# A change to a kernel

A Trainium2 kernel in raw Bass. Each change is traced through the code before it is run; then its result is given, and at the end why.

## The inputs

From the reference program:

~~~python
kernel_name = 'mk_adaln_d2_jaxref_r8_c8bb19'
~~~

The reference program's inputs, by name, type and shape:

~~~text
L0_attn_x: float32 [8, 512, 128]
L0_attn_w_qkv: float32 [128, 384]
L0_attn_w_proj: float32 [128, 128]
L0_attn_b_proj: float32 [128]
L0_ffn_gate_w: float32 [8, 128]
L0_ffn_expert_gate: float32 [8, 352, 128]
L0_ffn_expert_up: float32 [8, 352, 128]
L0_ffn_expert_down: float32 [8, 128, 352]
L0_ffn_shared_gate: float32 [352, 128]
L0_ffn_shared_up: float32 [352, 128]
L0_ffn_shared_down: float32 [128, 352]
L0_c: float32 [8, 128]
L0_wmod: float32 [128, 768]
L1_attn_w_qkv: float32 [128, 384]
L1_attn_w_proj: float32 [128, 128]
L1_attn_q_gamma: float32 [8]
L1_attn_q_beta: float32 [8]
L1_attn_k_gamma: float32 [8]
L1_attn_k_beta: float32 [8]
L1_ffn_wqkv: float32 [2, 128, 1536]
L1_ffn_q_scale: float32 [2, 64]
L1_ffn_k_scale: float32 [2, 64]
L1_ffn_wo: float32 [2, 512, 128]
L1_ffn_ln_g: float32 [2, 128]
L1_ffn_ln_b: float32 [2, 128]
L1_ffn_w1: float32 [2, 128, 682]
L1_ffn_b1: float32 [2, 682]
L1_ffn_w2: float32 [2, 341, 128]
L1_ffn_b2: float32 [2, 128]
L1_c: float32 [8, 128]
L1_wmod: float32 [128, 768]
~~~

## The kernel

This version passes the check below. Parts that the changes do not touch are left out, as marked.

~~~python
import numpy as np
import concourse.bass as bass
from concourse import mybir
from contextlib import ExitStack
F32 = mybir.dt.float32
BF16 = mybir.dt.bfloat16
U32 = mybir.dt.uint32
ALU = mybir.AluOpType
ACT = mybir.ActivationFunctionType
AX = mybir.AxisListType
B, S, C = 8, 512, 128
SLOTS = 2
NT = S // 128
H, DH = 16, 8
GRP = 4
NG = H // GRP
E, HID = 8, 352
CH = [128, 128, 96]
LH, LD, WIN = 8, 64, 64
# ... lines 20 to 24 left out
KR = TERMS * DH
MR = KR + 3
HALF = 64
RING = 8
TURN = (2, 3, 0, 1)
def columns(sizes):
    at, out = 0, {}
    for name, n in sizes:
        out[name] = (at, at + n)
# ... lines 34 to 44 stand in the diff
           ("w1", 2 * GH), ("w2", 3 * 128)]
VEC_SIZES = [("bproj", 1), ("qg", 1), ("qb", 1), ("kg", 1), ("kb", 1)] + [
    (f"{n}{d}", w) for d in range(DEPTH)
    for n, w in (("qs", 1), ("qsr", 1), ("ks", 1), ("ksr", 1), ("lg", 1), ("lb", 1), ("b1", 6), ("b2", 1))]
FFN_SIZES = [(f"{n}{d}", w) for d in range(DEPTH) for n, w in FFN_ONE]
CC, NC_ = columns(CONST_SIZES)
AC, NA_ = columns(ATT_SIZES)
MC, NM_ = columns(MOE_SIZES)
FC, NF_ = columns(FFN_SIZES)
VC, NV_ = columns(VEC_SIZES)
SC, NS_ = columns(SEL_SIZES)
def constants():
    t = {}
    t["ident"] = np.eye(128)
    t["center"] = np.eye(128) - 1.0 / 128
    blk = np.kron(np.ones((DH, DH)), np.eye(H)) / DH
    t["center8"] = np.eye(128) - blk
# ... lines 62 to 71 stand in the diff
    inv = (f4(1.0) / f4(10000.0) ** (np.arange(0, DH, 2, dtype=f4) / f4(DH))).astype(f4)
    fr = tok[None, :] * inv[:, None]
    cos, sin = np.cos(fr), np.sin(fr)
    t["cos"] = np.repeat(np.concatenate([cos, cos]), H, axis=0)
    t["sin"] = np.repeat(np.concatenate([-sin, sin]), H, axis=0)
    half = np.arange(0, LD, 2, dtype=f4)
    inv = (f4(1.0) / f4(10000.0) ** (half / f4(LD))).astype(f4)
    fr = tok[None, :] * inv[:, None]
    base = (half + f4(0.4 * LD)) / f4(1.4 * LD)
    scale = base[:, None] ** ((tok - S // 2) / f4(WIN // 2))[None, :]
    cos, sin = np.cos(fr), np.sin(fr)
    two = lambda a, b: np.tile(np.concatenate([a, b]), (2, 1))
    t["xa"] = two(8 * cos * scale, 8 * cos * scale)
    t["xb"] = two(-8 * sin * scale, 8 * sin * scale)
    t["xai"] = two(cos / scale, cos / scale)
# ... lines 87 to 96 stand in the diff
    for f in range(4):
# ... lines 98 to 104 stand in the diff
    i, j = np.arange(128)[:, None], np.arange(192)[None, :] - 64
    out[:, SC["mask"][0]:SC["mask"][1]] = np.where((i < j) | (i > j + WIN), MASKED, 0.0)
    return out
def schedule(only_head):
    head = [("x", 0)] + [(k, 0, 0) for k in ("lc", "ls", "lb")] + [("p", 0, 0, i) for i in range(4)] + \
        [("v", 0, 0), ("s", 0, 0, 0), ("s", 0, 0, 1)]
    start = [("x", 1)] + [(k, 0, 1) for k in ("lc", "ls", "lb")]
    att = [{}, {}]
    att[0].update({(0, 0): [("p", 0, 1, 0), ("p", 0, 1, 1)], (0, 1): [("p", 0, 1, 2), ("p", 0, 1, 3)],
                   (0, 2): [("v", 0, 1)]})
# ... lines 115 to 130 stand in the diff
    for k in range(32):
        moe.setdefault(41 + k // 3, []).append(("a", 1, k // 16, k % 16))
    moe[53] = [("m", 1, 0)]
    def norms(d, u):
        return [("nr", d, u)] + [("nb", d, u, f) for f in range(4)]
    def feed_forward(d, u):
# ... lines 137 to 143 stand in the diff
    f = feed_forward(0, 1)
    lp[1][0] = {0: f[0:1], 1: f[1:2], 2: f[2:3], 3: f[3:4], 4: f[4:6], 5: f[6:7], 6: f[7:9], 7: f[9:11]}
    lw = [{}, {}]
    for d in range(DEPTH):
        lw[d].update(zip(((2, 1), (3, 0), (3, 1), (4, 0), (4, 1)), ([st] for st in norms(d, 1))))
        lw[d].update(zip(((9, 1), (10, 0), (10, 1), (11, 0), (11, 1), (12, 0), (12, 1), (13, 0), (13, 1), (14, 0),
                          (14, 1)), ([st] for st in feed_forward(d, 0))))
    f = feed_forward(1, 1)
    end = [("o", 0), f[0], head[0], f[1], head[1], f[2], head[2], f[3], head[3], f[4], f[5], *head[4:6], f[6],
           *head[6:8], f[7], head[8], head[9], *f[8:10], head[10], f[10], ("o", 1)]
    order = [("one bank", "attention", 0)] + start
    for l in range(2):
# ... lines 156 to 159 left out
        for n in range(2 * NG):
            for t in range(NT):
                steps = att[l].get((n, t), [])
                order += steps[0:1]
                if t == 1 and n + 1 < 2 * NG:
# ... lines 165 to 183 left out
    before = {}
# ... lines 185 to 197 left out
def adaln_kernel(nc, x, consts, sel, ones, att_w, moe_w, ffn_w, vec, cT, wmod, out):
    ctx = ExitStack()
    with ctx:
# ... lines 201 to 203 left out
        def sem(name):
            s = ctx.enter_context(nc.semaphore(name))
            sems.append(s)
            return s
# ... lines 208 to 218 left out
        def K(n):
            return cst[:, CC[n][0]:CC[n][1]]
        def AW(n):
            return aw[:, AC[n][0]:AC[n][1]]
# ... lines 223 to 230 left out
        def SEL(n):
            return selb[:, SC[n][0]:SC[n][1]]
        ident = K("ident")
# ... lines 234 to 239 left out
        XC = [sb(f"XC{u}", [128, S]) for u in range(SLOTS)]
        SQ = [sb(f"SQ{u}", [128, S]) for u in range(SLOTS)]
        ve = sb("ve", [128, SLOTS, NT])
        rs = sb("rs", [128, SLOTS, NT])
        mhalf = sb("mhalf", [128, NT])
        st128 = sb("st128", [128, SLOTS, 128])
# ... lines 246 to 259 left out
        raw = [None, None]
        raw[1] = [part(S) for g in range(NG)]
        raw[0] = [part(S) for g in range(NG)]
# ... lines 263 to 306 left out
        rows = [XC[u][:, :].bitcast(BF16)[:, 0:S] for u in range(SLOTS)]
# ... lines 308 to 316 left out
        s_load = sem("s_load")
        s_pe0 = sem("s_pe0")
        s_act0 = sem("s_act0")
        s_dve0 = sem("s_dve0")
        s_pool0 = sem("s_pool0")
# ... lines 322 to 325 left out
        with nc.Block() as block:
            @block.sync
            def _(sp):
# ... lines 329 to 333 left out
            def _(pool):
# ... lines 335 to 339 left out
            def _(act):
# ... lines 341 to 343 left out
            def _(pe):
# ... lines 345 to 355 left out
            def _(dve):
# ... lines 357 to 369 left out
                for j in (2, 5):
                    g, a, s = m[:, :, j, :], mtmp[:, :, 0, :], mtmp[:, :, 1, :]
                    step(nc.vector.tensor_scalar(a, g, -1.0, None, ALU.mult))
                    step(nc.vector.tensor_tensor(a, a, g, ALU.max))
                    step(nc.vector.tensor_scalar(s, g, 0.0, 2.0, ALU.is_ge, ALU.mult))
                    step(nc.vector.tensor_scalar(s, s, 1.0, None, ALU.subtract))
                    step(nc.vector.tensor_scalar(a, a, 0.25, None, ALU.max))
                    step(nc.vector.tensor_tensor(g, a, s, ALU.mult))
                step(nc.vector.tensor_scalar(m[:, :, 6, :], m[:, :, 2, :], V_("bproj"), None, ALU.mult))
                step(nc.vector.tensor_scalar(m[:, 1, 6, :], m[:, 1, 2, :], 0.0, None, ALU.mult))
        x_in = [sem(f"x_in{u}") for u in range(SLOTS)]; step_mm = sem("step_mm"); step_read = [sem(f"step_read{i}") for i in range(2)]; f_r1 = sem("f_r1")
        mod_ready = sem("mod_ready")
        dve_link = sem("dve_link"); zeroed = sem("zeroed"); sp_first = sem("sp_first"); l_evp = sem("l_evp")
        ln_sq = sem("ln_sq")
        ln_rstd = sem("ln_rstd"); ln_h = sem("ln_h")
        at_sq = sem("at_sq"); at_sd = sem("at_sd")
        at_rs = sem("at_rs")
        sp_hi = sem("sp_hi"); sp_r = sem("sp_r"); sp_pool = sem("sp_pool"); sp_mid = sem("sp_mid"); sp_done = sem("sp_done")
        vaug_one = sem("vaug_one")
        st_wr = [sem(f"st_wr{u}") for u in range(SLOTS)]
        st_rd = [sem(f"st_rd{i}") for i in range(RING)]
# ... lines 391 to 397 stand in the diff
        cb_rd = [sem(f"cb_rd{u}") for u in range(4)]
        hx_ready = sem("hx_ready"); mo_g = sem("mo_g"); mo_u = sem("mo_u"); mo_sl = sem("mo_sl")
        mo_hd = sem("mo_hd"); mo_dn = sem("mo_dn"); x_moe = sem("x_moe")
        sh_ready = [sem(f"sh_ready{u}") for u in range(SLOTS)]; tb_ready = sem("tb_ready")
        f_main = sem("f_main"); f_rot = sem("f_rot"); f_cp = sem("f_cp"); f_sq = sem("f_sq")
        f_t1 = sem("f_t1"); f_t2 = sem("f_t2"); f_tt = sem("f_tt"); f_stat = sem("f_stat")
        f_v = sem("f_v"); f_vc = sem("f_vc"); f_n2 = sem("f_n2"); f_sd = sem("f_sd"); f_rn = sem("f_rn")
        l_s = sem("l_s"); l_nm = sem("l_nm"); l_ex = sem("l_ex"); l_p = sem("l_p")
        l_tr = sem("l_tr"); l_ev = sem("l_ev"); l_pv = sem("l_pv"); l_o = sem("l_o")
        w1_gl = sem("w1_gl")
        x_last = sem("x_last"); o_dma = sem("o_dma")
# ... lines 409 to 416 left out
        NU = SLOTS * NG
# ... lines 418 to 427 left out
        def program(turn, only_head):
            start, att_steps, moe_steps, lp_steps, lw_steps, end_steps, STEP, bank6_steps = schedule(only_head)
            def read(engine, *name):
                _, b, n = STEP[name]
                engine.wait_ge(step_read[b], n + 1)
# ... lines 433 to 440 left out
            with nc.Block() as block:
                @block.sync
                def _(sp):
# ... lines 444 to 468 left out
                    def maximum_rows(l, n):
                        sp.wait_ge(m_spl, l * NU + n + 1)
# ... lines 471 to 479 left out
                    def weights_out(u):
                        read(sp, "c", u)
                        sp.dma_start(scr_c[u, :, :], cbT[u][0:E, :]).then_inc(cb_wr, 16)
# ... lines 483 to 522 left out
                def _(pe):
                    mm = nc.tensor.matmul
                    def to_rows(dst, u, k):
                        src = stp[u][:, :, :, :].rearrange("p t j k -> p (t j k)")
                        d = dst[0:3 * k, :].bitcast(BF16)
                        for t in range(NT):
                            r = nc.tensor.transpose(d[:, t * 128:(t + 1) * 128], src[:, t * 3 * k:(t + 1) * 3 * k], identb)
                        return r
                    def stack_loaded(l, n):
                        pe.wait_ge(st_rd[n], 4 * 16 * (l + 1))
                    def score_operands(n, s):
                        t, hh = divmod(s, GRP)
                        half, pair = divmod(hh, 2)
                        rows_q = slice(HALF * half, HALF * half + KR)
                        return qst[rows_q, n, pair, t * 128:(t + 1) * 128], kst[rows_q, n, pair, :]
                    def step(kind, *a):
                        if kind == "s":
                            return
                        _, b, n = STEP[(kind, *a)]
# ... lines 542 to 548 stand in the diff
                            for t in range(NT):
                                r = nc.tensor.transpose(o[:, cols(t)], xin[u][:, 0, t, :], ident)
                        elif kind == "lc":
                            if a[0] == 0:
                                read(pe, "x", u)
                            elif a[0] < 4:
                                pe.wait_ge(*((x_att, u + 1), (x_moe, u + 1), (x_att, SLOTS + u + 1))[a[0] - 1])
                            else:
                                pe.wait_ge(sh_ready[u], 2 * (a[0] - 4) + 2)
                            r = mm(o[:, :], K("center"), (X if a[0] < 4 else SH)[u][:, :], start=True, stop=True)
                        elif kind == "ls":
                            pe.wait_ge(ln_sq, ln_n(a[0], u) + 1)
                            for t in range(NT):
                                r = mm(o[:, t:t + 1], SQ[u][:, cols(t)], K("inv"), start=True, stop=True)
# ... lines 563 to 570 stand in the diff
                            w = (AW("q0"), AW("qr0"), AW("k0"), AW("kr0"))[i] if l == 0 else wqc[:, i, :]
                            r = mm(o[:, :], w, Hh[u][:, :], start=True, stop=True)
                        elif kind == "v":
                            for t in range(NT):
                                r = mm(o[:, cols(t)], Hh[u][:, cols(t)], AW(f"v{a[0]}"), start=True, stop=True)
                        elif kind == "hs":
                            for i in range(2):
                                pe.wait_ge(at_sq, 2 * u + i + 1)
                                for t in range(NT):
                                    r = mm(o[:, (2 * t + i) * H:(2 * t + i + 1) * H], (SQ[u], G[u])[i][:, cols(t)],
                                           K("blk16"), start=True, stop=True)
                        elif kind == "hr":
                            pe.wait_ge(at_rs, u + 1)
                            r = to_rows(o, u, 2 * H)
                        elif kind == "hb":
                            read(pe, "hr", u)
                            r = mm(o[:, :], SEL("h")[0:6 * H, a[1] * 128:(a[1] + 1) * 128], rows[u][0:6 * H, :],
                                   start=True, stop=True)
                        elif kind == "a":
                            l, n, s = a
                            if s == 0:
                                stack_loaded(l, n)
                            r = mm(o[:, :], *score_operands(n, s), start=True, stop=True)
                        elif kind == "m":
                            l, n = a
                            if l and n < 2:
                                read(pe, "a", l, n, 15)
# ... lines 598 to 621 stand in the diff
                                r = mm(o[:, t * E:(t + 1) * E], Hh[u][:, cols(t)], MW("gate"), start=True, stop=True)
                        elif kind == "c":
                            pe.wait_ge(gt_comb, u + 1)
                            for t in range(NT):
                                r = nc.tensor.transpose(o[0:E, cols(t)], comb[u][:, t, :], ident)
                        elif kind == "nr":
                            pe.wait_ge(f_rn, a[0] * SLOTS + u + 1)
                            r = to_rows(o, u, 16)
                        elif kind == "nb":
                            read(pe, "nr", a[0], u)
                            r = mm(o[:, :], SEL("n")[0:48, a[2] * 128:(a[2] + 1) * 128], rows[u][0:48, :],
                                   start=True, stop=True)
                        elif kind == "wo":
                            pe.wait_ge(l_o, (a[0] * NW + (u + 1) * 8) // 2)
                            for f in range(4):
                                r = mm(o[:, :], FW("wo", a[0])[:, f * 128:(f + 1) * 128], qk[u][:, f, :],
                                       start=(f == 0), stop=(f == 3))
                        elif kind in ("fg", "fa"):
                            d, _, c = a
                            pe.wait_ge(ln_h, ln_n(4 + d, u) + 1)
                            w = (kind == "fg") * GH + 128 * c
# ... lines 643 to 652 left out
                        r.then_inc(step_mm, 1)
                    def attention(l):
                        def score_for_max(n, s):
# ... lines 656 to 660 left out
                            mm(bank[i % 3][:, :], *score_operands(n, s), start=True, stop=True).then_inc(a_mm, 1)
                        def score_minus_max(n, t, k):
# ... lines 663 to 666 left out
                            if t == 0 and k == 0:
                                pe.wait_ge(m_row, 48 * (l * NU + n + 1))
# ... lines 669 to 673 left out
                        def weigh_values(n, t):
                            u, g = divmod(n, NG)
                            v = n * 16 + t * GRP
                            pe.wait_ge(e_done, l * NU * 16 + v + GRP)
                            if t == 0:
# ... lines 679 to 682 left out
                                else:
                                    pe.wait_ge(o_raw, l * NU + n)
# ... lines 685 to 697 left out
                        else:
                            pe.wait_ge(mo_hd, 54)
                            pe.wait_ge(x_moe, SLOTS)
                            pe.wait_ge(step_read[0], bank6_steps["attention", 1])
# ... lines 702 to 721 left out
                    def moe():
# ... lines 723 to 729 left out
                        pe.wait_ge(e_done, NU * 16)
                        pe.wait_ge(o_raw, NU)
                        pe.wait_ge(a_mx, NU * 16)
                        for m, (u, e, c) in enumerate(units):
# ... lines 734 to 741 left out
                            if e and c == 0:
                                pe.wait_ge(hx_ready, u * E + e)
# ... lines 744 to 753 left out
                    def local_layer(d):
                        for u in slots:
                            pe.wait_ge(sh_ready[u], 2 * d + 1)
                            if (d, u) == (0, 0):
                                pe.wait_ge(e_done, 2 * NU * 16)
# ... lines 759 to 823 left out
                        def values(w):
                            u, t, hq = w // 8, w // 2 % 4, w % 2
                            pe.wait_ge(l_ev, d * NW + w + 1)
                            if w == 0:
                                pe.wait_ge(step_read[0], bank6_steps["local", d])
# ... lines 829 to 876 left out
                def _(act):
                    fn = nc.scalar.activation
                    def step(kind, *a):
                        if kind == "s":
                            return split(*a)
                        k, b, _ = STEP[(kind, *a)]
                        o = bank[6 + b]
                        u = a[-1]
                        if kind == "x":
                            act.wait_ge(step_mm, k + 1)
                            fn(X[u][:, :], o[:, :], ACT.Copy).then_inc(step_read[b], 1)
                        elif kind == "lc":
                            act.wait_ge(step_mm, k + 1)
                            fn(SQ[u][:, :], o[:, :], ACT.Square).then_inc(ln_sq, 1)
                            fn(XC[u][:, :], o[:, :], ACT.Copy).then_inc(step_read[b], 1)
                        elif kind == "p" and a[0] == 1:
                            _, u, i = a
                            act.wait_ge(step_mm, k + 1)
                            fn((SQ[u], G[u])[i][:, :], o[:, :], ACT.Square).then_inc(at_sq, 1)
                            fn((qf, kf)[i][u], o[:, :], ACT.Copy).then_inc(step_read[b], 1)
                        elif kind == "v":
                            act.wait_ge(step_mm, k + 1)
                            act.wait_ge(vaug_one, at_n(a[0], u) + 1)
                            fn(vaug[u][:, :, :, 0:DH].rearrange("p t h c -> p (t h) c"),
                               o[:, :].rearrange("p (a c) -> p a c", c=DH), ACT.Copy).then_inc(step_read[b], 1)
# ... lines 902 to 913 stand in the diff
                                .then_inc(step_read[b], 1)
                        elif kind == "g":
                            read(act, "g", u)
                            fn(lg[u], lg[u], ACT.Exp).then_inc(gt_exp, 1)
                        elif kind == "c":
                            act.wait_ge(step_mm, k + 1)
                            fn(cbT[u][0:E, :], o[0:E, :], ACT.Copy).then_inc(step_read[b], 1)
                        elif kind == "fg":
                            d, u, c = a
                            act.wait_ge(step_mm, k + 1)
                            fn(gated[u][c][0:GC[c], :], o[0:GC[c], :], ACT.Identity,
                               bias=V_(f"b1{d}")[0:GC[c], 3 + c:4 + c]).then_inc(step_read[b], 1)
                            if c == 2:
                                for c in range(3):
                                    read(act, "fg", d, u, c)
                                    fn(gated[u][c][0:GC[c], :], gated[u][c][0:GC[c], :], ACT.Gelu).then_inc(w1_gl, 1)
                        elif kind == "o":
                            act.wait_ge(step_mm, k + 1)
                            fn(G[u][:, :], o[:, :], ACT.Copy).then_inc(step_read[b], 1)
                    def split(l, u, only=None):
                        for i in range(2) if only is None else (only,):
                            act.wait_ge(sp_hi, at_n(l, u) * 2 + i + 1)
                            fn(piece(u, i, 0), (qf, kf)[i][u], ACT.Copy).then_inc(sp_first, 1)
                            k = split_n(l, u) * 2 + i
                            act.wait_ge(sp_r, k + 1)
                            fn(piece(u, i, 1), rem[u], ACT.Copy).then_inc(sp_mid, 1)
                    def attention(l):
                        for n in range(NU):
                            for t in range(NT):
                                for hh in range(GRP):
                                    v = l * NU * 16 + n * 16 + t * GRP + hh
                                    act.wait_ge(s_mm, v + 1)
                                    if n * 16 + t * GRP + hh >= PTB:
                                        act.wait_ge(pv_done, (v - PTB) // GRP + 1)
# ... lines 948 to 957 left out
                    def evacuate(l, n):
                        u, g = divmod(n, NG)
                        act.wait_ge(pv_done, (l * NU + n + 1) * NT)
                        fn(raw[u][g], bank[5][:, :], ACT.Copy).then_inc(o_raw, 1)
                    def moe():
                        for m in range(SLOTS * (E + 1) * 3):
# ... lines 964 to 967 left out
                            fn(sl[u][m % 2][0:c, :], bank[2 * (m % 2)][0:c, :], ACT.Silu).then_inc(mo_sl, 1)
                            for st in moe_steps.get(m, []):
                                step(*st)
                    def local_layer(d):
                        for u in slots:
                            for i in range(8):
# ... lines 974 to 977 left out
                                fn(qs[i % 2], bank[2 * (i % 2)][:, :], ACT.Copy).then_inc(f_cp, 1)
# ... lines 979 to 981 left out
                                fn(sqr[i % 3], qs[i % 2], ACT.Square).then_inc(f_sq, 1)
                                if i % 2:
                                    t = i // 2
                                    act.wait_ge(f_v, (d * SLOTS + u) * NT + t + 1)
                                    fn(vv[u][:, t, :], bank[5][:, :], ACT.Copy).then_inc(f_vc, 1)
                                if u and i == 0:
                                    act.wait_ge(f_n2, d * SLOTS + 1)
                                    fn(st128[:, 0, 0:64], st128[:, 0, 0:64], ACT.Sqrt).then_inc(f_sd, 1)
                                for st in lp_steps[d][u].get(i, []):
                                    step(*st)
                        def transposed(w):
# ... lines 993 to 996 left out
                            if t:
                                fn(ptp[w % 2][:, 0:256].rearrange("p (h q) -> p h q", h=4),
                                   bank[5][:, :].rearrange("p (h q) -> p h q", h=4)[:, :, 0:64], ACT.Copy).then_inc(l_evp, 1)
                            fn(ptc[w % 2], bank[4][:, :], ACT.Copy).then_inc(l_ev, 1)
                        def output(w):
                            u, t = w // 8, w // 2 % 4
                            act.wait_ge(l_pv, d * NW + w + 1)
                            fn(qk[u][:, 0:4, t * 128:(t + 1) * 128],
                               bank[6][:, :].rearrange("p (f t) -> p f t", f=4), ACT.Copy).then_inc(l_o, 1)
# ... lines 1006 to 1039 left out
                def _(dve):
                    tt, ts, stt = nc.vector.tensor_tensor, nc.vector.tensor_scalar, nc.vector.scalar_tensor_tensor
                    links = [0]
                    def link(ins):
                        links[0] += 1
                        ins.then_inc(dve_link, 1)
                        dve.wait_ge(dve_link, links[0])
                    def three_parts(u, k, done):
                        src = st128[:, u, 0:NT * k].rearrange("p (t k) -> p t k", t=NT)
                        r = strem[:, u, 0:NT * k].rearrange("p (t k) -> p t k", t=NT)
                        q = stp[u][:, :, :, :].rearrange("p t j k -> p (t j k)")[:, 0:NT * 3 * k] \
                            .rearrange("p (t j k) -> p t j k", t=NT, j=3)
                        link(nc.vector.tensor_copy(q[:, :, 0, :], src))
                        link(tt(r, src, q[:, :, 0, :], ALU.subtract))
                        link(nc.vector.tensor_copy(q[:, :, 1, :], r))
                        tt(q[:, :, 2, :], r, q[:, :, 1, :], ALU.subtract).then_inc(done, 1)
                    def split(l, u, only=None):
                        for i in range(2) if only is None else (only,):
# ... lines 1058 to 1063 left out
                            tt(rem[u], f, piece(u, i, 0), ALU.subtract).then_inc(sp_r, 1)
                            dve.wait_ge(sp_mid, m + 1)
                            tt(piece(u, i, 2), rem[u], piece(u, i, 1), ALU.subtract).then_inc(sp_done, 1)
                    def step(kind, *a):
                        if kind == "s":
                            return split(*a)
                        k, b, _ = STEP[(kind, *a)]
                        o = bank[6 + b]
                        u = a[-1]
                        if kind == "ls":
                            dve.wait_ge(step_mm, k + 1)
                            ts(ve[:, u, :], o[:, 0:NT], 1e-5, None, ALU.add).then_inc(step_read[b], 1)
                        elif kind == "lb":
                            i = a[0]
                            dve.wait_ge(step_mm, k + 1)
                            read(dve, "lc", i, u)
                            tt(XC[u][:, :], XC[u][:, :], o[:, :], ALU.mult).then_inc(step_read[b], 1)
                            read(dve, kind, *a)
                            if i < 4:
                                ts(Hh[u][:, :], XC[u][:, :], MOD(i // 2, 3 * (i % 2) + 1, u), MOD(i // 2, 3 * (i % 2), u),
                                   ALU.mult, ALU.add).then_inc(ln_h, 1)
# ... lines 1085 to 1087 left out
                        elif kind == "p" and a[0] == 0:
                            _, u, i = a
                            f = (qf, kf)[i // 2][u]
                            dve.wait_ge(step_mm, k + 1)
                            if i % 2 == 0:
                                tt(f, o[:, :], K("cos"), ALU.mult).then_inc(step_read[b], 1)
                            else:
                                if i == 3:
                                    dve.wait_ge(sp_hi, at_n(0, u) * 2 + 1)
                                tt(ropet[u], o[:, :], K("sin"), ALU.mult).then_inc(step_read[b], 1)
                                read(dve, kind, *a)
                                tt(f, f, ropet[u], ALU.add).then_inc(sp_hi, 1)
                        elif kind == "hs":
                            dve.wait_ge(step_mm, k + 1)
                            ts(st128[:, u, :], o[:, 0:128], 1e-5, None, ALU.add).then_inc(step_read[b], 1)
# ... lines 1103 to 1105 left out
                        elif kind == "hb":
                            u, i = a
                            f = (qf, kf)[i][u]
                            dve.wait_ge(step_mm, k + 1)
                            read(dve, "p", 1, u, i)
                            tt(f, f, o[:, :], ALU.mult).then_inc(step_read[b], 1)
                            read(dve, kind, *a)
                            ts(f, f, V_(("qg", "kg")[i]), V_(("qb", "kb")[i]), ALU.mult, ALU.add).then_inc(sp_hi, 1)
                            if i:
                                split(1, u)
                        elif kind == "a":
                            dve.wait_ge(step_mm, k + 1)
                            c = row_of(a[2])
                            nc.vector.tensor_reduce(mx[a[1] % 2][:, c:c + 1], o[:, :], axis=AX.X,
                                                    op=ALU.max).then_inc(step_read[b], 1)
                        elif kind == "m":
                            l, n = a
                            dve.wait_ge(step_mm, k + 1)
                            if l * NU + n >= 2:
                                dve.wait_ge(m_row, 48 * (l * NU + n - 1))
                            m = m3[n % 2]
                            link(ts(m[:, 0, :], o[0:16, 0:128], -1.0, None, ALU.mult))
                            stt(mneg[:, :], o[0:16, 0:128], -1.0, m[:, 0, :], ALU.mult, ALU.subtract) \
                                .then_inc(step_read[b], 1)
                            read(dve, kind, *a)
# ... lines 1131 to 1145 stand in the diff
                        elif kind == "g":
                            one = lambda v, n: v.unsqueeze(2).to_broadcast([128, NT, n])
                            dve.wait_ge(step_mm, k + 1)
                            p = o[:, 0:NT * E].rearrange("p (t e) -> p t e", t=NT)
                            link(nc.vector.tensor_reduce(s4[u], p, axis=AX.X, op=ALU.max))
                            tt(lg[u], p, one(s4[u], E), ALU.subtract).then_inc(step_read[b], 1)
                            dve.wait_ge(gt_exp, u + 1)
                            l3 = lg[u]
                            link(nc.vector.tensor_reduce(s4[u], l3, axis=AX.X, op=ALU.add))
                            link(nc.vector.reciprocal(s4[u], s4[u]))
                            link(tt(l3, l3, one(s4[u], E), ALU.mult))
                            for t in range(NT):
                                link(nc.vector.max(top[u][:, t, :], lg[u][:, t, :]))
                            for t in range(NT):
                                link(nc.vector.max_index(topi[u][:, t, :], top[u][:, t, :], lg[u][:, t, :]))
                            link(nc.vector.tensor_copy(topf[u], topi[u]))
                            link(tt(s4[u], top[u][:, :, 0], top[u][:, :, 1], ALU.add))
                            link(ts(s4[u], s4[u], 1e-20, None, ALU.add))
                            link(nc.vector.reciprocal(s4[u], s4[u]))
                            link(tt(w2v[u], top[u][:, :, 0:2], one(s4[u], 2), ALU.mult))
                            io = K("iota8").unsqueeze(1).to_broadcast([128, NT, E])
# ... lines 1167 to 1169 left out
                            tt(comb[u], comb[u], c2[u], ALU.add).then_inc(gt_comb, 1)
                        elif kind == "nb":
                            _, u, f = a
                            dve.wait_ge(step_mm, k + 1)
                            tt(qk[u][:, 4 + f, :], qk[u][:, 4 + f, :], o[:, :], ALU.mult).then_inc(step_read[b], 1)
                        elif kind == "wo":
                            dve.wait_ge(step_mm, k + 1)
                            tt(Hh[u][:, :], Hh[u][:, :], o[:, :], ALU.add).then_inc(step_read[b], 1)
                            read(dve, kind, *a)
                            shift(u)
                        elif kind == "fa":
                            d, u, c = a
                            dve.wait_ge(step_mm, k + 1)
                            dve.wait_ge(w1_gl, (d * SLOTS + u) * 3 + c + 1)
                            stt(gated[u][c][0:GC[c], :], o[0:GC[c], :], V_(f"b1{d}")[0:GC[c], c:c + 1],
                                gated[u][c][0:GC[c], :], ALU.add, ALU.mult).then_inc(step_read[b], 1)
                        elif kind == "f2":
                            dve.wait_ge(step_mm, k + 1)
                            stt(Hh[u][:, :], o[:, :], V_(f"b2{a[0]}"), Hh[u][:, :], ALU.add, ALU.add) \
                                .then_inc(step_read[b], 1)
# ... lines 1190 to 1192 left out
                            else:
                                stt(X[u][:, :], Hh[u][:, :], MOD(1, 5, u), X[u][:, :], ALU.mult, ALU.add).then_inc(x_last, 1)
                    def shift(u):
                        nc.vector.tensor_copy(SH[u][0:64, :], Hh[u][0:64, :])
                        nc.vector.tensor_copy(SH[u][64:128, 1:S], Hh[u][64:128, 0:S - 1]).then_inc(sh_ready[u], 1)
# ... lines 1198 to 1228 left out
                    def moe():
# ... lines 1230 to 1249 left out
                    def local_layer(d):
# ... lines 1251 to 1253 left out
                        for i, (t, s) in enumerate((("xa", "qs"), ("xb", "qsr"), ("xai", "ks"), ("xbi", "ksr"))):
                            ts(tab[:, i, :], K(t), V_(f"{s}{d}"), None, ALU.mult).then_inc(tb_ready, 1)
# ... lines 1256 to 1261 left out
                        def squared_norms(u):
                            dve.wait_ge(f_stat, (d * SLOTS + u + 1) * 8)
                            ts(st128[:, u, 0:64], bank[4][:, 0:64], 1e-24, None, ALU.max).then_inc(f_n2, 1)
                        def reciprocal_norms(u):
                            if u == 0:
                                dve.wait_ge(f_sd, d + 1)
                                nc.vector.reciprocal(st128[:, u, 0:64], st128[:, u, 0:64]).then_inc(f_r1, 1)
                            dve.wait_ge(f_r1, d * SLOTS + u + 1)
                            three_parts(u, 16, f_rn)
                        for u in slots:
                            rotated(u, 0)
                            for i in range(8):
# ... lines 1274 to 1278 left out
                                tt(qk[u][:, i, :], qk[u][:, i, :], xt[i % 2], ALU.add).then_inc(f_tt, 1)
# ... lines 1280 to 1343 left out
                def _(pool):
                    tt = nc.gpsimd.tensor_tensor
                    def norm_step(i, u):
                        read(pool, "ls", i, u)
                        tt(rs[:, u, :], ve[:, u, :], mhalf[:, :], ALU.pow).then_inc(ln_rstd, 1)
                    def reciprocal_norms(d, u):
                        pool.wait_ge(f_n2, d * SLOTS + u + 1)
                        n = st128[:, u, 0:64]
                        tt(n, n, mhalf[:, 0:1].to_broadcast([128, 64]), ALU.pow).then_inc(f_r1, 1)
                    def value_tile(l, u):
                        nc.gpsimd.memset(vaug[u], 0.0).then_inc(zeroed, 1)
                        pool.wait_ge(zeroed, at_n(l, u) + 1)
                        nc.gpsimd.memset(vaug[u][:, :, :, DH:DH + 1], 1.0).then_inc(vaug_one, 1)
                    def scaled(m):
# ... lines 1358 to 1361 left out
                        tt(hx[u][e % 2], Hh[u][:, :], cb[m % 4], ALU.mult).then_inc(hx_ready, 1)
# ... lines 1363 to 1372 left out
                    for i in range(2):
# ... lines 1374 to 1379 left out
                        tt(rem[1], f, p[0], ALU.subtract).then_inc(sp_pool, 1)
# ... lines 1381 to 1383 left out
                        tt(p[2], rem[1], p[1], ALU.subtract).then_inc(sp_done, 1)
                    norm_step(1, 0)
                    pool.wait_ge(pv_done, NU * NT)
# ... lines 1387 to 1389 left out
                    for e in range(2, E):
                        scaled(e)
                    scaled(E)
                    norm_step(2, 0)
                    value_tile(1, 0)
                    for e in range(1, E):
                        scaled(E + e)
                    norm_step(2, 1)
                    value_tile(1, 1)
                    norm_step(3, 0)
                    for d in range(DEPTH):
                        for u in slots:
                            for i in range(8):
                                j = (d * SLOTS + u) * 8 + i
                                pool.wait_ge(tb_ready, 4 * (d + 1))
                                pool.wait_ge(f_cp, j + 1)
                                if u or i >= 2:
                                    pool.wait_ge(f_tt, j - 1)
                                tt(xt[i % 2], qs[i % 2], tab[:, 2 * (i // 4), :], ALU.mult).then_inc(f_t1, 1)
                                if d == 0 and u == 0 and i == 6:
                                    norm_step(3, 1)
                                if d == 1 and u == 0 and i == 2:
                                    norm_step(4, 1)
                        reciprocal_norms(d, 1)
                        norm_step(4 + d, 0)
                    norm_step(5, 1)
                    head()
            nc.gpsimd.sem_clear(range(first, last + 1))
            nc.all_engine_barrier()
        program(None, True)
        with nc.Fori(0, B // SLOTS) as turn:
            program(turn, False)
def lay_out(v):
    f = {k: np.asarray(a) for k, a in v.items()}
    def pad(a, rows):
        out = np.zeros((rows,) + a.shape[1:], a.dtype)
        out[:a.shape[0]] = a
        return out
    def swapped(w, width):
        return np.roll(w.reshape(w.shape[0], -1, width), width // 2, axis=2).reshape(w.shape)
    def by_dim(w):
        return w.reshape(-1, H, DH).transpose(0, 2, 1).reshape(w.shape)
    att = {}
    w = f["L0_attn_w_qkv"]
    q, k, att["v0"] = w[:, :C], w[:, C:2 * C], w[:, 2 * C:]
    att["q0"], att["k0"], att["qr0"], att["kr0"] = (by_dim(a) for a in (q, k, swapped(q, DH), swapped(k, DH)))
# ... lines 1436 to 1445 stand in the diff
        w = np.concatenate([f["L0_ffn_" + s_][None], f["L0_ffn_" + e_]])
        moe[n] = w.transpose(2, 0, 1).reshape(C, -1)
    w = np.concatenate([f["L0_ffn_shared_down"][None], f["L0_ffn_expert_down"]]).transpose(2, 0, 1)
    moe["d"] = pad(w, 384).reshape(3, 128, E + 1, C).transpose(1, 2, 0, 3).reshape(128, -1)
    moe_w = np.concatenate([moe[n] for n, _ in MOE_SIZES], axis=1)
    ffn, vec = {}, {}
    twice = lambda a: np.concatenate([a, a])
    col = lambda a: a.reshape(-1, 1)
    for d in range(DEPTH):
        w = f["L1_ffn_wqkv"][d]
        q, k, ffn[f"v{d}"] = w[:, :QKV], w[:, QKV:2 * QKV], w[:, 2 * QKV:]
        ffn[f"q{d}"], ffn[f"qr{d}"] = q, swapped(q, LD)
        ffn[f"k{d}"], ffn[f"kr{d}"] = k, swapped(k, LD)
        ffn[f"wo{d}"] = f["L1_ffn_wo"][d].reshape(4, 128, C).transpose(1, 0, 2).reshape(128, -1)
        ffn[f"w1{d}"] = f["L1_ffn_w1"][d]
        ffn[f"w2{d}"] = pad(f["L1_ffn_w2"][d], 384).reshape(3, 128, C).transpose(1, 0, 2).reshape(128, -1)
        for n, src in (("qs", "q_scale"), ("ks", "k_scale")):
            a = f["L1_ffn_" + src][d]
            vec[f"{n}{d}"] = col(twice(a))
            vec[f"{n}r{d}"] = col(twice(np.roll(a, LD // 2)))
        vec[f"lg{d}"], vec[f"lb{d}"] = col(f["L1_ffn_ln_g"][d]), col(f["L1_ffn_ln_b"][d])
# ... lines 1467 to 1491 left out
~~~

## The check

Each version is built for the chip and then run in the instruction-level simulator with its race detector on. The run must end, and the outputs must be finite and agree with the reference within bounds. A version can fail by a data race, a semaphore race, a deadlock, NaN or inf, wrong values, a read of memory that it has not written, or a refusal by the build. The simulator fills memory that was never written with NaN and refuses most reads of bytes that still belong to an earlier tile. The race detector takes semaphore waits and drains, with what follows from them, as order. Queue order serves between TensorE's matmuls and transposes, except in the row-tile case below; on another engine it does not order a compute instruction's write after an earlier compute instruction's read, whatever the distance. It also counts as data races, when nothing orders them, two engines on one PSUM bank and 32-partition quadrant, reads included; two matmuls from different row tiles of one tiling mode into one bank and quadrant; and two Pool instructions in which different Q7 cores both read or both write the same 16 partitions, the cores being counted from each operand's start partition. A wait on an engine's compute instruction covers its earlier compute instructions. Most reads of SBUF or PSUM bytes last written under another tensor's name are refused, padding included.

## Change 1, to the kernel above

~~~diff
--- before.py
+++ after.py
@@ -34,11 +34,11 @@
         at += n
     return out, at
 CONST_SIZES = [("ident", 128), ("center", 128), ("center8", 128), ("inv", 1), ("blk16", H), ("blk2", 2),
-               ("sel4", GRP), ("iota8", E), ("cos", S), ("sin", S), ("xa", S), ("xb", S), ("xai", S),
+               ("iota8", E), ("cos", S), ("sin", S), ("xa", S), ("xb", S), ("xai", S),
                ("xbi", S)]
-SEL_SIZES = [("o", NG * 128), ("h", 2 * 128), ("n", 4 * 128), ("ident", 128), ("mask", 192)]
+SEL_SIZES = [("h", 2 * 128), ("n", 4 * 128), ("ident", 128), ("mask", 192)]
 ATT_SIZES = [("q0", 128), ("qr0", 128), ("k0", 128), ("kr0", 128), ("v0", 128), ("qT1", 128),
-             ("kT1", 128), ("v1", 128), ("p0", NG * 128), ("p1", NG * 128)]
+             ("kT1", 128), ("v1", 128), ("p0", 128), ("p1", 128)]
 MOE_SIZES = [("gate", E), ("g", (E + 1) * HID), ("u", (E + 1) * HID), ("d", (E + 1) * 3 * 128)]
 QKV = 4 * 128
 FFN_ONE = [("q", QKV), ("qr", QKV), ("k", QKV), ("kr", QKV), ("v", QKV), ("wo", 4 * 128),
@@ -62,10 +62,6 @@
     t["inv"] = np.full((128, 1), 1.0 / 128)
     t["blk16"] = np.tile(np.eye(H), (DH, 1)) / DH
     t["blk2"] = np.kron(np.eye(2), np.ones((LD, 1)))
-    sel = np.zeros((128, GRP))
-    for j in range(GRP):
-        sel[32 * j + DH, j] = 1.0
-    t["sel4"] = sel
     t["iota8"] = np.tile(np.arange(E), (128, 1))
     f4 = np.float32
     tok = np.arange(S, dtype=f4)
@@ -87,10 +83,7 @@
     t["xbi"] = two(-sin / scale, sin / scale)
     return np.concatenate([t[n].astype(np.float32) for n, _ in CONST_SIZES], axis=1)
 def selectors():
-    o, h, n = np.zeros((3, H, NG, GRP, 32)), np.zeros((3, 2 * H, 2, DH, H)), np.zeros((3, 16, 4, 2, LD))
-    for g in range(NG):
-        for k in range(GRP):
-            o[:, GRP * g + k, g, k] = 1.0
+    h, n = np.zeros((3, 2 * H, 2, DH, H)), np.zeros((3, 16, 4, 2, LD))
     for k in range(2):
         for head in range(H):
             h[:, k * H + head, k, :, head] = 1.0
@@ -98,7 +91,7 @@
         for k in range(2):
             n[:, (4 + f) * 2 + k, f, k] = 1.0
     out = np.zeros((128, NS_), np.float32)
-    for name, a in (("o", o), ("h", h), ("n", n)):
+    for name, a in (("h", h), ("n", n)):
         a = a.reshape(a.shape[0] * a.shape[1], -1)
         out[:a.shape[0], SC[name][0]:SC[name][1]] = a
     out[:, SC["ident"][0]:SC["ident"][1]] = np.eye(128)
@@ -115,16 +108,17 @@
     att[1].update({(0, 0): [("lc", 2, 1), ("ls", 2, 1)], (0, 1): [("lb", 2, 1)],
                    (0, 2): [("p", 1, 1, 0), ("p", 1, 1, 1)], (0, 3): [("hs", 1), ("v", 1, 1)],
                    (1, 0): [("hr", 1)], (1, 1): [("hb", 1, 0), ("hb", 1, 1)]})
-    def way_out(l, u):
-        return [[("dn", l, u)], [("dr", l, u)], [("db", l, u, 0), ("db", l, u, 1)],
-                [("db", l, u, 2), ("db", l, u, 3)], [("y", l, u)], [("lc", 2 * l + 1, u)],
-                [("ls", 2 * l + 1, u)], [("lb", 2 * l + 1, u)]]
+    def normalised(l, u):
+        return [[(k, 2 * l + 1, u)] for k in ("lc", "ls", "lb")]
+    def way_out(l):
+        return [[("ot", l, 1, NG - 1)], [("ob", l, 1)], [("y", l, 1)]] + normalised(l, 1)
     for l in range(2):
-        for k, steps in enumerate(way_out(l, 0)):
-            att[l][divmod(4 * NG + 2 + k, NT)] = steps
-    att[0][(6, 3)] = [("g", 0)]
-    att[0][(7, 2)] = [("c", 0)]
-    moe = {k + 1: steps for k, steps in enumerate(way_out(0, 1))}
+        att[l].update(zip(((2, 0), (2, 2), (3, 2), (4, 2), (4, 3), (5, 0), (5, 1), (5, 2), (5, 3)),
+                          [[("ot", l, 0, g)] for g in range(NG)] + [[("ob", l, 0)], [("y", l, 0)]] + normalised(l, 0)))
+        att[l].update(zip(((6, 0), (6, 2), (7, 2)), [[("ot", l, 1, g)] for g in range(NG - 1)]))
+    att[0][(6, 1)] = [("g", 0)]
+    att[0][(7, 0)] = [("c", 0)]
+    moe = {k + 1: steps for k, steps in enumerate(way_out(0))}
     moe.update({10: [("g", 1)], 13: [("c", 1)], 29: [("lc", 2, 0)], 30: [("ls", 2, 0)], 31: [("lb", 2, 0)],
                 32: [("p", 1, 0, 0), ("p", 1, 0, 1), ("hs", 0)], 33: [("v", 1, 0)], 34: [("hr", 0)],
                 35: [("hb", 0, 0), ("hb", 0, 1)]})
@@ -137,7 +131,7 @@
         return [("wo", d, u)] + [(k, 4 + d, u) for k in ("lc", "ls", "lb")] + \
             [(k, d, u, c) for k in ("fg", "fa") for c in range(3)] + [("f2", d, u)]
     lp = [[{}, {}], [{}, {}]]
-    lp[0][0] = dict(enumerate(way_out(1, 1)))
+    lp[0][0] = dict(enumerate(way_out(1)))
     for d in range(DEPTH):
         n = norms(d, 0)
         lp[d][1] = {3: n[0:1], 4: n[1:3], 6: n[3:5]}
@@ -391,7 +385,6 @@
         ones_rd = sem("ones_rd")
         a_mm = sem("a_mm"); a_mx = sem("a_mx"); m_spl = sem("m_spl"); m_row = sem("m_row")
         s_mm = sem("s_mm"); e_done = sem("e_done"); pv_done = sem("pv_done"); o_raw = sem("o_raw"); o_clear = sem("o_clear")
-        den_rec = sem("den_rec")
         x_att = sem("x_att")
         gt_exp = sem("gt_exp"); gt_comb = sem("gt_comb")
         cb_wr = sem("cb_wr")
@@ -542,7 +535,7 @@
                         if n:
                             pe.wait_ge(step_read[b], n)
                         o = bank[6 + b]
-                        u = a[0] if kind in ("hb", "a", "m") else a[1] if kind in ("p", "db", "nb", "fg", "fa") else a[-1]
+                        u = a[0] if kind in ("hb", "a", "m") else a[1] if kind in ("p", "ot", "nb", "fg", "fa") else a[-1]
                         cols = lambda t: slice(t * 128, (t + 1) * 128)
                         if kind == "x":
                             pe.wait_ge(x_in[u], 16)
@@ -563,8 +556,7 @@
                         elif kind == "lb":
                             pe.wait_ge(ln_rstd, ln_n(a[0], u) + 1)
                             for t in range(NT):
-                                r = mm(o[:, cols(t)], rs[:, u, t:t + 1].to_broadcast([128, 128]), ident,
-                                       start=True, stop=True)
+                                r = nc.tensor.transpose(o[:, cols(t)], rs[:, u, t:t + 1].to_broadcast([128, 128]), ident)
                         elif kind == "p":
                             l, _, i = a
                             pe.wait_ge(ln_h, ln_n(2 * l, u) + 1)
@@ -598,24 +590,19 @@
                             else:
                                 pe.wait_ge(a_mx, a_count(l, n, 16))
                             r = nc.tensor.transpose(o[0:16, 0:128], mx[n % 2][:, :], ident)
-                        elif kind == "dn":
-                            pe.wait_ge(o_raw, a[0] * NU + (u + 1) * NG)
+                        elif kind == "ot":
+                            l, _, g = a
+                            pe.wait_ge(o_raw, l * NU + u * NG + g + 1)
+                            for t in range(NT):
+                                r = nc.tensor.transpose(o[:, cols(t)], raw[u][g][:, cols(t)], ident)
+                        elif kind == "ob":
                             for g in range(NG):
-                                for t in range(NT):
-                                    c = (t * NG + g) * GRP
-                                    r = mm(o[:, c:c + GRP], raw[u][g][:, cols(t)], K("sel4"), start=True, stop=True)
-                        elif kind == "dr":
-                            pe.wait_ge(den_rec, a[0] * SLOTS + u + 1)
-                            r = to_rows(o, u, H)
-                        elif kind == "db":
-                            read(pe, "dr", a[0], u)
-                            r = mm(o[:, :], SEL("o")[0:3 * H, a[2] * 128:(a[2] + 1) * 128], rows[u][0:3 * H, :],
-                                   start=True, stop=True)
+                                read(pe, "ot", a[0], u, g)
+                            for t in range(NT):
+                                r = nc.tensor.transpose(o[:, cols(t)], SQ[u][:, cols(t)], ident)
                         elif kind == "y":
-                            for g in range(NG):
-                                read(pe, "db", a[0], u, g)
-                                r = mm(o[:, :], AW(f"p{a[0]}")[:, g * 128:(g + 1) * 128], raw[u][g],
-                                       start=(g == 0), stop=(g == NG - 1))
+                            read(pe, "ob", a[0], u)
+                            r = mm(o[:, :], AW(f"p{a[0]}"), raw[u][0], start=True, stop=True)
                         elif kind == "g":
                             pe.wait_ge(ln_h, ln_n(1, u) + 1)
                             for t in range(NT):
@@ -902,12 +889,15 @@
                         elif kind == "hs":
                             read(act, "hs", u)
                             fn(st128[:, u, :], st128[:, u, :], ACT.Sqrt).then_inc(at_sd, 1)
-                        elif kind in ("hr", "dr", "nr"):
+                        elif kind in ("hr", "nr"):
                             n = 3 * H * (2 if kind == "hr" else 1)
                             act.wait_ge(step_mm, k + 1)
                             fn(rows[u][0:n, :], o[0:n, :].bitcast(BF16)[:, 0:S], ACT.Copy).then_inc(step_read[b], 1)
                         elif kind == "hb" and a[1] == 1:
                             split(1, a[0])
+                        elif kind == "ob":
+                            act.wait_ge(step_mm, k + 1)
+                            fn(raw[u][0], o[:, :], ACT.Copy).then_inc(step_read[b], 1)
                         elif kind == "y":
                             act.wait_ge(step_mm, k + 1)
                             fn(XC[u][:, :], o[:, :], ACT.Identity, scale=MOD(a[0], 2, u), bias=MOD(a[0], 6, u)) \
@@ -1131,15 +1121,15 @@
                             link(nc.vector.tensor_copy(m[:, 1, :], mneg[:, :]))
                             tt(m[:, 2, :], mneg[:, :], m[:, 1, :], ALU.subtract).then_inc(m_spl, 1)
                             dve.wait_ge(m_spl, l * NU + n + 1)
-                        elif kind == "dn":
+                        elif kind == "ot":
+                            _, u, g = a
                             dve.wait_ge(step_mm, k + 1)
-                            nc.vector.reciprocal(st128[:, u, 0:64], o[:, 0:64]).then_inc(step_read[b], 1)
-                            read(dve, kind, *a)
-                            three_parts(u, H, den_rec)
-                        elif kind == "db":
-                            l, u, g = a
-                            dve.wait_ge(step_mm, k + 1)
-                            tt(raw[u][g], raw[u][g], o[:, :], ALU.mult).then_inc(step_read[b], 1)
+                            p = o[:, :].rearrange("p (t h r) -> p t h r", t=NT, h=GRP)
+                            d = st128[:, u, 0:NT * GRP].rearrange("p (t h) -> p t h", t=NT)
+                            link(nc.vector.reciprocal(d, p[:, :, :, DH]))
+                            tt(SQ[u][:, :].rearrange("p (t h e) -> p t h e", t=NT, h=H)[:, :, GRP * g:GRP * g + GRP, :],
+                               p[:, :, :, 0:DH], d.unsqueeze(3).to_broadcast([128, NT, GRP, DH]), ALU.mult) \
+                                .then_inc(step_read[b], 1)
                         elif kind == "y":
                             read(dve, kind, *a)
                             tt(X[u][:, :], X[u][:, :], XC[u][:, :], ALU.add).then_inc(x_att, 1)
@@ -1436,10 +1426,7 @@
     w = f["L1_attn_w_qkv"]
     att["qT1"], att["kT1"], att["v1"] = by_dim(w[:, :C]).T, by_dim(w[:, C:2 * C]).T, w[:, 2 * C:]
     for l in range(2):
-        wp = f[f"L{l}_attn_w_proj"].reshape(NG, GRP, DH, C)
-        out = np.zeros((GRP, 32, NG, C), wp.dtype)
-        out[:, :DH] = wp.transpose(1, 2, 0, 3)
-        att[f"p{l}"] = out.reshape(128, NG * C)
+        att[f"p{l}"] = f[f"L{l}_attn_w_proj"]
     att_w = np.concatenate([att[n] for n, _ in ATT_SIZES], axis=1)
     moe = {"gate": f["L0_ffn_gate_w"].T}
     for n, s_, e_ in (("g", "shared_gate", "expert_gate"), ("u", "shared_up", "expert_up")):
~~~

### Trace

1. Hunks in order.
 - Tables: `sel4` and SEL `o` go; `p0` and `p1` shrink from 512 to 128 columns.
 - `constants` and `selectors`: the matching arrays go.
 - `schedule`: `dn, dr, db×4, y, lc, ls, lb` become `ot` per group, `ob`, `y`, `lc`, `ls`, `lb`. `way_out` shrinks from 8 entries to 6. `g` and `c` for slot 0 move to (6,1) and (7,0).
 - `den_rec` goes.
 - PE: `u` is decoded for `ot`; `lb` becomes transposes; `ot` transposes `raw`, `ob` transposes `SQ`, `y` is one matmul.
 - ACT: `dr` goes; `ob` copies into `raw[u][0]`.
 - DVE: `ot` writes `st128[:, u, 0:16]` and `SQ[u]`.
 - `lay_out`: `p{l}` is the plain projection.

2. Is the `ot` arithmetic right? `raw[u][g]` is [128, 512] with row 32*j + r. Its transpose puts tokens on partitions and column t*128 + 32*j + r in one 2 KiB bank. `"p (t h r)"` with t=4, h=4 gives r=32, and `p[:, :, :, DH]` is r=8, the row `sel4` used to select. `d` is [128, 4, 4]. The multiply writes `SQ` at t*128 + (4g+h)*8 + e, columns 32g to 32g+31 of each block. Four groups fill 128 columns. `ob` turns them into row head*8 + e, the plain row order of `w_proj`. The values hold.

3. Operand rules: the multiply has one PSUM tensor input and one SBUF input, both starting at partition 0, with three free dims at most. The Trainium skill's PSUM page allows a single PSUM tensor input on VectorE, and this has one. `link` orders the reciprocal before its reader. Only `tt` increments `step_read`, so each step counts once. Legal.

4. The `lb` transpose: the input is `rs[:, u, t:t+1]` broadcast to [128,128], and in.T @ ident gives out[i, j] = rs[j], as the old matmul did. Each `t` writes its own 128 columns in fp32. Same values.

5. `SQ[u]` hazards. Its earlier readers are PE `ls` and `hs`. DVE writes after `dve.wait_ge(step_mm, k + 1)` for `ot`, a later PE instruction, so those reads are over. `ob` reads `SQ` after `read(pe, "ot", a[0], u, g)` for all four g. The next ACT write is `lc` Square, after its own `step_mm`, later than `ob`. Whether another buffer aliases `SQ` is in left-out lines.

6. `raw[u][0]`: ACT writes it after `ob` finishes on PE, later than the `ot` that read it. `y` reads it after `read(pe, "ob", ...)`. The next evacuation waits on a later `pv_done`. Closed.

7. `st128[:, u, 0:16]`: the reciprocal of g+1 overwrites what `tt` of g reads on DVE, and queue order does not order that. The chain is `step_read` of g, then PE `wait_ge(step_read[b], n)`, then `step_mm`, then DVE. It holds when both steps share a bank. Where g=2 at (7,2) is followed by g=3 in the MoE or local part, the bank choice is in left-out lines. Possible, not shown.

8. Attention positions, l=0, slot 0: nine keys and nine values. `ot` 0 at (2,0) needs `o_raw` 1; `ot` 1 at (2,2) needs 2; `ot` 2 at (3,2) needs 3; `ot` 3 at (4,2) needs 4. The old `dn` waited for 4 at (4,2), so the tightest distance is unchanged. Slot 1: (6,0) needs 5, (6,2) needs 6, (7,2) needs 7, the same distance or looser. `g` at (6,1) follows `lb` at (5,3), and `c` at (7,0) follows `g`. No key collides with the printed ones.

9. MoE: `way_out(0)` lands at m = 1 to 6, with `lb` at 6 before `g` at 10. The Pool's `norm_step(1, 1)` is in left-out lines after `pv_done` and before `for e in range(2, E)`. Nothing printed makes it depend on a unit past 5.

10. Local layer: `lp[0][0] = dict(enumerate(way_out(1)))`. Old indices were dn 0, dr 1, db 2 and 3, y 4, lc 5, ls 6, lb 7. New ones are ot 0, ob 1, y 2, lc 3, ls 4, lb 5. PE `lb` waits `pe.wait_ge(ln_rstd, ln_n(a[0], u) + 1)`. For (3, 1) that increment comes only from Pool `norm_step(3, 1)`, still under `if d == 0 and u == 0 and i == 6`. This line is untouched.

11. What does Pool need to reach it? At i=6, j=6: `pool.wait_ge(f_cp, j + 1)` is f_cp ≥ 7, and `f_tt` ≥ 5. The seventh `f_cp` is ACT's copy of `bank[2 * (i % 2)]` for i=6, which needs PE's projection 6. PE meets `lb` among the steps of i=5. If it issues projection i and then step i, it stands at ln_rstd with projection 6 unissued. Then ACT cannot copy, Pool cannot pass i=6, and `ln_rstd` never rises: a cycle PE → Pool → ACT → PE.

12. Could PE run one projection ahead of its steps? Then projection 6 precedes `lb`; f_cp reaches 7, DVE's i=4 add gives f_tt 5, and the cycle is gone. The PE loop is left out. The printed layout keeps the pair tight elsewhere: for d=1, `ls` is at 2, `norm_step(4, 1)` at i == 2, `lb` at 3. The old (3,1) had ls 6, norm 6, lb 7. Both put the norm strictly before the index of `lb`; the new layout alone puts it after. ACT takes its steps after item i, which fits the plain order on PE.

13. Remaining: `dr` and `db` have no `read` left in the printed code, and `den_rec` has no waiter left. `u` for `ot` is a[1] on PE and unpacked on DVE. ACT has no `ot` branch and needs none.

14. Weighing: values, operands and `SQ`/`raw` ordering hold. The `st128` reuse across a bank change is only possible. The moved `lb` at 5 against the Pool norm at i == 6 closes a wait cycle, unless the unseen PE loop leads by one projection. A hang in the first local layer is the forecast, with that lead as the main way it could pass.

Verdict before the run: it deadlocks (chance of passing: 35 in 100).

### Result

The version deadlocked.

~~~text
DeadlockException: Deadlock detected!
simulate(): machine quiescent with 14 timeline(s) still parked — deadlock:
  Core 0: PL waits for ACT, ACT waits for PE, PE waits for PL.
  The program has branches, so an instruction said to be still to come may never run.
  Core 0: PL is stuck at I-7795 (EventSemaphore, just before kernel.py:1398): f_cp (Sem168) is 6 and must be >= 7. ACT I-5097 (Activation, kernel.py:968) adds 1 on each pass of its loop, and ACT is stuck in that loop at I-5141; 31 more instructions would add to it.
  Core 0: ACT is stuck at I-5141 (EventSemaphore, just before kernel.py:968): f_main (Sem166) is 6 and must be >= 7. PE I-2597 (Matmult, kernel.py:757) adds 1 on each pass of its loop, and PE is stuck in that loop at I-2671; 31 more instructions would add to it.
  Core 0: PE is stuck at I-2671 (Matmult, kernel.py:559): ln_rstd (Sem117) is 6 and must be >= 7. PL I-7689 (TensorTensor, kernel.py:1338) adds 1 on each pass of its loop, and PL is stuck in that loop at I-7795; 11 more instructions would add to it.
  Core 0: DVE is stuck at I-6965 (
~~~

## Trying a fix

Step 11 found it: PL lacks `f_cp` 7, ACT lacks `f_main` 7, and PE's `lb` of (3, 1) lacks `ln_rstd` 7. The repair issues `norm_step(3, 1)` at i == 4, beside the moved `ls`. The DVE line is cut.

~~~diff
--- before.py
+++ after.py
@@ -1397,5 +1397,5 @@
                                     pool.wait_ge(f_tt, j - 1)
                                 tt(xt[i % 2], qs[i % 2], tab[:, 2 * (i // 4), :], ALU.mult).then_inc(f_t1, 1)
-                                if d == 0 and u == 0 and i == 6:
+                                if d == 0 and u == 0 and i == 4:
                                     norm_step(3, 1)
                                 if d == 1 and u == 0 and i == 2:
~~~

The norm then follows Pool's product 4, meets `ls` at index 4 and precedes `lb` at 5. This is the old 6, 6, 7 pattern moved by two, and `norm_step(4, 1)` keeps 2, 2, 3. The order of norms, and so the `ln_rstd` counts, stays. The main risk is a fault hidden behind the hang; as for the `st128` reuse across a bank change in step 7, which comes before the hang, later self-waits on DVE likely cover it. Chance of passing: 84 in 100.

The patched version passed the check.

The pass confirms that issuing `norm_step(3, 1)` at i == 4 ends the wait cycle; the patched version was not run on a chip. The patch cures the fault: it moves one Pool instruction with the wait in front of it, adds no wait, and the whole change stays. The forecast's "later self-waits on DVE likely cover it" guessed at left-out lines, and the pass does not show what orders the `st128` reuse.

## Why change 1 failed

Each engine works through its own stream, and a wait blocks everything behind it. The Trainium skill's overview states the first half, with semaphores as the only synchronisation; the code and the message show the second. A chip would therefore hang too (not run). The Pool line also stood in the earlier passing kernel, where `lb` of (3, 1) at index 7 protected it.

The trace in hindsight. The trace's forecast of a deadlock was right, and step 11 decided it. Step 12's doubt, a PE loop that leads by one projection, rested on left-out lines; the result settles it, since `f_main` is 6 when PE stands at `lb`, so the plain order holds. Step 9 leaned on left-out Pool lines, and step 5 left aliasing open for the same reason. Step 7's possible `st128` race is in the patched version too, whose `ot` lines are the same; it passed the race detector, so the check has no objection there.

To carry over. When a change moves steps in a schedule table, check every producer on another engine whose place does not move with the table, here the one at `i == 6`, against the new place of its waiter, and follow what the producer must itself wait for before reaching that index.
